# A change to a kernel

A Trainium2 kernel in raw Bass. Each change is traced through the code before it is run; then its result is given, and at the end why.

## The inputs

From the reference program:

~~~python
kernel_name = 'mk_dlrm_tower_d1_rec_r8_79d60f'
~~~

The reference program's inputs, by name, type and shape:

~~~text
dense_ctx: float32 [2048, 16]
ids: int32 [2048, 40]
tbl_0: float32 [125000, 32]
tbl_1: float32 [12500, 32]
tbl_2: float32 [1250, 32]
tbl_3: float32 [125000, 32]
tbl_4: float32 [125000, 32]
tbl_5: float32 [1000, 32]
tbl_6: float32 [125000, 32]
tbl_7: float32 [1250, 32]
tbl_8: float32 [1250, 32]
tbl_9: float32 [12500, 32]
tbl_10: float32 [1000, 32]
tbl_11: float32 [1000, 32]
tbl_12: float32 [12500, 32]
tbl_13: float32 [125000, 32]
tbl_14: float32 [1000, 32]
tbl_15: float32 [1250, 32]
tbl_16: float32 [1250, 32]
tbl_17: float32 [125000, 32]
tbl_18: float32 [125000, 32]
tbl_19: float32 [1250, 32]
tbl_20: float32 [1000, 32]
tbl_21: float32 [1000, 32]
tbl_22: float32 [12500, 32]
tbl_23: float32 [1000, 32]
tbl_24: float32 [1250, 32]
tbl_25: float32 [12500, 32]
tbl_26: float32 [12500, 32]
tbl_27: float32 [1250, 32]
tbl_28: float32 [12500, 32]
tbl_29: float32 [1000, 32]
tbl_30: float32 [1000, 32]
tbl_31: float32 [1000, 32]
tbl_32: float32 [1000, 32]
tbl_33: float32 [1250, 32]
tbl_34: float32 [1000, 32]
tbl_35: float32 [1000, 32]
tbl_36: float32 [1000, 32]
tbl_37: float32 [1000, 32]
tbl_38: float32 [1000, 32]
tbl_39: float32 [1000, 32]
W_top1: float32 [32, 512]
b_top1: float32 [512]
W_top2: float32 [512, 256]
b_top2: float32 [256]
W_top3: float32 [256, 1]
L0_rec_W: float32 [780, 32, 32]
L0_rec_dense_w: float32 [780, 16]
L0_rec_dense_b: float32 [16]
L0_rec_gamma: float32 [16]
L0_rec_beta: float32 [16]
~~~

## The kernel

This version passes the check below. Parts that the changes do not touch are left out, as marked.

~~~python
from contextlib import ExitStack
import concourse.bass as bass
from concourse import mybir
F32 = mybir.dt.float32
F32R = mybir.dt.float32r
F16 = mybir.dt.float16
BF16 = mybir.dt.bfloat16
I32 = mybir.dt.int32
ALU = mybir.AluOpType
ACT = mybir.ActivationFunctionType
AX_X = mybir.AxisListType.X
P = 128
BATCH = 2048
FIELDS = 40
E = 32
D = 16
CH = 256
NCH = BATCH // CH
BT = CH // P
R = P // E
NC = FIELDS // R
H1, H2 = 512, 256
K1 = H1 // P
K2 = H2 // P
LN_EPS = 1e-3
GROUPS = [(c, a, R if a < c else R - 1) for c in range(NC) for a in range(c + 1)]
NG = len(GROUPS)
TILE0 = [sum(n for _, _, n in GROUPS[:g]) for g in range(NG + 1)]
NT = TILE0[-1]
STEP_START = [c * (c + 1) // 2 for c in range(NC + 1)]
LOOKED = 2
SMALL = (5, 10, 11, 14, 20, 21, 23, 29)
ORDER = SMALL + tuple(f for f in range(FIELDS) if f not in SMALL)
TABLE = 1000
KT = 8
KP = TABLE // KT
HT = KT // 2
FETCHED = NC - LOOKED
T_SLOTS = 3
Q_SLOTS = 3
XT_SLOT = [0, 1, 2, 3, 0, 1, 2, 0, 1, 3]
XT_SLOTS = max(XT_SLOT) + 1
ROW_SLOTS = 4
LAG = 2
W_PIECES = [(0, 3), (3, 5), (5, 7), (7, 9), (9, 10)]
STAGED = 3
W_TILES = [(TILE0[STEP_START[c0]], TILE0[STEP_START[c1]]) for c0, c1 in W_PIECES]
DOUBLE_AT = {4: 5, 10: 6, 16: 7, 22: 8, 32: 9}
LOOK_AT = {33 + t: (0, t) for t in range(KT)} | {42 + t: (1, t) for t in range(KT)}
MASK_AT = {g - 1: at for g, at in LOOK_AT.items()}
TURN_AT = {40: 0, 49: 1, 51: 2, 0: 3, 3: 4, 9: 5, 15: 6, 21: 7, 28: 8, 31: 9}
HIGH_AT = {g + 1: c for g, c in TURN_AT.items()}
AHEAD = 3
TOWER_AT = {5: "sum", 17: "turn", 18: 0, 19: 1, 20: 2, 23: 3, 24: "wide0", 26: "wide1", 27: "last"}
NORM_AT = 7
def build(nc, ids, small_ids, iota_in, ctx_in, W_in, dw_in, w1_in, w2_in, w3_in, b2_in, rows_in, ident_in, sel_in, *rest):
    tables, out = rest[:FIELDS], rest[FIELDS]
    with ExitStack() as ctx:
        def sb(name, shape, dt):
            return ctx.enter_context(nc.sbuf_tensor(name, shape, dt))
        def sem(name):
            return ctx.enter_context(nc.semaphore(name))
# ... lines 63 to 66 left out
        xt = sb("xt", [P, XT_SLOTS, CH], F32)
        rows = sb("rows", [P, ROW_SLOTS, BT, P], F32)
        parts = sb("parts", [P, 2, 2, CH], F32R)
        ids_all = sb("ids_all", [P, NCH, FETCHED * R * BT], I32)
        look_w = sb("look_w", [P, KT, 3, P], BF16)
        iota = sb("iota", [P, KT], F32)
        ident = sb("ident", [P, P], F32)
# ... lines 74 to 76 left out
        w2 = sb("w2", [P, K1, H2], F32)
# ... lines 78 to 85 left out
        hid1 = sb("hid1", [P, K1, CH], F32)
        hid2 = sb("hid2", [P, K2, CH], F32)
        h_parts = hid2[:, 0, :]
        y_sb = zct[0:1, :]
        masks = hid1[:, :, :].rearrange("p k b -> p (k b)").bitcast(BF16).rearrange("p (s c) -> p s c", s=2)
        ids16 = hid2[:, :, :].rearrange("p k b -> p (k b)").bitcast(F16)
        raw_tables = [x[:, :, :].rearrange("p k b -> p (k b)") for x in (hid1, w2)]
        raw_ids = xt[0:NCH * LOOKED * R, 0, :].bitcast(I32)
        part_ids = xt[0:NCH * LOOKED * R, 1, 0:CH // 2].bitcast(F16)
        flat_q = q_buf[:, :, :, :].rearrange("p g r b -> p (g r b)")
        flat_dw = dw[:, :, :].rearrange("p t d -> p (t d)")
        w_raw = []
# ... lines 98 to 106 left out
        t_ps = ctx.enter_context(nc.psum_tensor("t_ps", [P, T_SLOTS, R, CH], F32))
        side_ps = ctx.enter_context(nc.psum_tensor("side_ps", [P, 2, CH], F32))
        h_ps = ctx.enter_context(nc.psum_tensor("h_ps", [P, CH], F32))
        turn_ps = side_ps[:, 0, :]
        tower_ps = side_ps[:, 1, :]
        tables_split = nc.dram_tensor("tables_split", [LOOKED, P, KT * 3 * P], BF16, kind="Internal").ap()
        ids_small = nc.dram_tensor("ids_small", [NCH * LOOKED, R * CH], F16, kind="Internal").ap()
        x_spill = nc.dram_tensor("x_spill", [2, 2, E, R, CH], F32, kind="Internal").ap()
        ids_in = sem("ids_in")
        consts_in = sem("consts_in")
        ident_loaded, dw_loaded = sem("ident_loaded"), sem("dw_loaded")
        raw_in = [sem(f"raw_in{n}") for n in range(len(W_PIECES))]
        w_high_ready, w_split = sem("w_high_ready"), sem("w_split")
        w_top_ready, w_low_ready = sem("w_top_ready"), sem("w_low_ready")
        w_in = [sem(f"w_in{n}") for n in range(len(W_PIECES))]
        neg_made, zc_filled, h_cleared, look_cleared = (sem("neg_made"), sem("zc_filled"), sem("h_cleared"),
                                                        sem("look_cleared"))
        tables_in = [sem(f"tables_in{n}") for n in range(LOOKED)]
        tables_high, tables_rest, tables_mid = sem("tables_high"), sem("tables_rest"), sem("tables_mid")
        tables_low = sem("tables_low")
        tables_out = [sem(f"tables_out{n}") for n in range(LOOKED)]
        iota_loaded, small_in, small_ready, small_out = (sem("iota_loaded"), sem("small_in"), sem("small_ready"),
                                                         sem("small_out"))
        ids16_loaded, mask_ready, looked_up = sem("ids16_loaded"), sem("mask_ready"), sem("looked_up")
        half_loaded = [sem(f"half_loaded{n}") for n in range(2)]
        gathered = [sem(f"gathered{n}") for n in range(ROW_SLOTS)]
        turned, xt_ready, high_ready = sem("turned"), sem("xt_ready"), sem("high_ready")
        less_high, parts_ready = sem("less_high"), sem("parts_ready")
# ... lines 135 to 141 left out
        y_taken, y_stored = sem("y_taken"), sem("y_stored")
        block = ctx.enter_context(nc.Block())
        NORM_STEPS = 8
        PER_SLOT = FETCHED // ROW_SLOTS * R * BT * 16
        def by_part(c):
            return raw_tables[c][0:KP, :].rearrange("p (r t e) -> p r t e", r=R, t=KT)
        def split_tables(s):
            return look_w[0:KP, :, s, :].rearrange("p t (r e) -> p r t e", r=R)
        @block.sync
        def _(sp):
            def load_ctx(k):
                sp.dma_start(zc[:, :, D:2 * D], ctx_in[k]).then_inc(ctx_loaded, 16)
            def store_y(k):
                sp.wait_ge(y_taken, k + 1)
                sp.dma_start(out[k * CH:(k + 1) * CH, :].rearrange("b o -> o b"), y_sb).then_inc(y_stored, 16)
            def send_block(k, c):
                m, n = c % 2, k * NC + c
                sp.wait_ge(parts_ready, n + 1)
                if n >= 2:
                    sp.wait_ge(x_stacked[m], 32 * (n // 2))
                for r in range(R):
                    sp.dma_start(x_spill[m, :, :, r, :].rearrange("s e b -> e s b"),
                                 parts[E * r:E * r + E, m, :, :].bitcast(F32)).then_inc(spilled[m], 16)
            def stack_block(k, c):
                m, n = c % 2, k * NC + c
                sp.wait_ge(spilled[m], R * 16 * (n // 2 + 1))
                if k:
                    last_use = STEP_START[NC - 1] + c
                    sp.wait_ge(multiplied, (k - 1) * NG + last_use + 1)
                for half in range(2):
                    sp.dma_start(x_a[64 * half:64 * half + 64, c, :, :].bitcast(F32),
                                 x_spill[m].rearrange("s e r b -> (s e) r b")).then_inc(x_stacked[m], 16)
            def load_ids16(k, c):
                n = k * LOOKED + c
                if n:
                    sp.wait_ge(mask_ready, n * KT)
                if k > 1:
                    sp.wait_ge(lay3, k - 1)
                sp.dma_start(ids16, ids_small[n:n + 1, :].to_broadcast([P, R * CH])).then_inc(ids16_loaded, 16)
            def load_half(k, c, h):
                n = k * LOOKED + c
                if n == 1:
                    sp.wait_ge(tables_out[0], 16)
                sp.wait_ge(looked_up, (n - 1) * KT + HT * (h + 1))
                sp.dma_start(look_w[:, HT * h:HT * h + HT, :, :],
                             tables_split[c, :, HT * 3 * P * h:HT * 3 * P * (h + 1)]
                             .rearrange("p (t s c) -> p t s c", t=HT, s=3)).then_inc(half_loaded[h], 16)
            sp.dma_start(ids_all[:, :, :], ids).then_inc(ids_in, 16)
            sp.dma_start(raw_ids, small_ids).then_inc(small_in, 16)
            for c in reversed(range(LOOKED)):
                for r in range(R):
                    sp.dma_start(raw_tables[c][0:KP, r * KT * E:(r + 1) * KT * E],
                                 tables[ORDER[R * c + r]].rearrange("(p t) e -> p (t e)", t=KT))\
                      .then_inc(tables_in[c], 16)
            sp.dma_start(iota[:, :], iota_in).then_inc(iota_loaded, 16)
            sp.dma_start(ident[:, :], ident_in).then_inc(ident_loaded, 16)
            def load_raw(n):
                t0, t1 = W_TILES[n]
                sp.dma_start(w_raw[n], W_in[:, t0 * E:t1 * E]).then_inc(raw_in[n], 16)
            def keep_tables(c):
                sp.wait_ge(tables_low, LOOKED - c)
                sp.dma_start(tables_split[c], look_w[:, :, :, :].rearrange("p t s c -> p (t s c)"))\
                  .then_inc(tables_out[c], 16)
            def load_w(n):
                t0, t1 = W_TILES[n]
                sp.wait_ge(w_split, n + 1)
                if n >= STAGED:
                    for m in range(STAGED):
                        sp.wait_ge(w_in[m], 128)
                size = (t1 - t0) * E
                for q in range(P // E):
                    for part in range(2):
                        sp.dma_start(w_a[64 * part:64 * part + E, t0 * P + q * size:t0 * P + (q + 1) * size].bitcast(F32),
                                     w_stage[n][E * q:E * q + E, part, :].bitcast(F32)).then_inc(w_in[n], 16)
            for n in (0, 1, 2, 4):
                load_raw(n)
            sp.wait_ge(small_ready, 1)
            sp.dma_start(ids_small.rearrange("n (r b) -> (n r) b", r=R), part_ids).then_inc(small_out, 16)
            keep_tables(1)
            sp.wait_ge(small_out, 16)
            load_ids16(0, 0)
            load_w(0)
            sp.wait_ge(w_split, 3)
            load_raw(3)
            keep_tables(0)
            load_w(1)
            load_half(0, 1, 0)
            load_ids16(0, 1)
            load_half(0, 1, 1)
            send_block(0, 0)
            stack_block(0, 0)
            load_w(2)
            load_w(3)
            sp.dma_start(dw[:, :, :], dw_in).then_inc(dw_loaded, 16)
            load_w(4)
            send_block(0, 1)
            send_block(0, 2)
            stack_block(0, 1)
            stack_block(0, 2)
            for n in range(STAGED, len(W_PIECES)):
                sp.wait_ge(w_in[n], 128)
# ... lines 243 to 247 left out
            for k in range(NCH):
                for c in range(NC):
                    if c == 8 and k + 1 < NCH:
                        load_ids16(k + 1, 0)
                    if c == 8 and k:
                        store_y(k - 1)
                    if c >= AHEAD:
                        send_block(k, c)
                        stack_block(k, c)
                    if c == 5 and k + 1 < NCH:
                        load_half(k + 1, 0, 0)
                        load_half(k + 1, 0, 1)
                if k:
                    sp.wait_ge(y_stored, 16 * k)
                    load_ctx(k)
                if k + 1 < NCH:
                    load_half(k + 1, 1, 0)
                    load_ids16(k + 1, 1)
                    load_half(k + 1, 1, 1)
                    send_block(k + 1, 0)
                    stack_block(k + 1, 0)
                    send_block(k + 1, 1)
                    send_block(k + 1, 2)
                    stack_block(k + 1, 1)
                    stack_block(k + 1, 2)
            store_y(NCH - 1)
            sp.wait_ge(y_stored, 16 * NCH)
        @block.gpsimd
        def _(pool):
            pool.wait_ge(ids_in, 16)
            for k in range(NCH):
                for j in range(FETCHED):
                    n = k * FETCHED + j
                    if n >= ROW_SLOTS:
                        pool.wait_ge(turned, n - ROW_SLOTS + 1)
                    for r in range(R):
                        for t in range(BT):
                            i = (R * j + r) * BT + t
                            pool.indirect_dma_start(
                                rows[:, j % ROW_SLOTS, t, E * r:E * r + E], None, tables[ORDER[R * (j + LOOKED) + r]],
                                bass.IndirectOffsetOnAxis(ids_all[:, k, i:i + 1], 0))\
                                .then_inc(gathered[j % ROW_SLOTS], 16)
            for m in range(ROW_SLOTS):
                pool.wait_ge(gathered[m], NCH * PER_SLOT)
        @block.scalar
        def _(act):
            copy = ACT.Copy
            def first_parts(k, c, first):
                if c < LOOKED:
                    act.wait_ge(looked_up, (k * LOOKED + c + 1) * KT)
                else:
                    act.wait_ge(turned, k * FETCHED + c - LOOKED + 1)
                before = [x for x in range(c) if XT_SLOT[x] == XT_SLOT[c]]
                if before:
                    act.wait_ge(multiplied, k * NG + STEP_START[before[-1] + 1])
                elif not first:
                    step = max(x for x in range(NC) if XT_SLOT[x] == XT_SLOT[c])
                    act.wait_ge(multiplied, k * NG - NG + STEP_START[step + 1])
                nc.scalar.activation(xt[:, XT_SLOT[c], :], turn_ps, copy).then_inc(xt_ready, 1)
                if not first or c >= 2:
                    act.wait_ge(spilled[c % 2], k * (NC // 2 * R * 16) + R * 16 * (c // 2))
                nc.scalar.activation(parts[:, c % 2, 0, :], turn_ps, copy).then_inc(high_ready, 1)
            def low_part(k, c):
                act.wait_ge(less_high, k * NC + c + 1)
                nc.scalar.activation(parts[:, c % 2, 1, :], turn_ps, copy).then_inc(parts_ready, 1)
            def split_w(n):
                act.wait_ge(raw_in[n], 16)
                nc.scalar.activation(w_stage[n][:, 0, :], w_raw[n], copy).then_inc(w_high_ready, 1)
            def double_w(c):
                cols = slice(TILE0[STEP_START[c]] * P, TILE0[STEP_START[c + 1]] * P)
                for n, (c0, c1) in enumerate(W_PIECES):
                    if c0 == c:
                        act.wait_ge(w_in[n], 128)
                nc.scalar.activation(w_a[E:2 * E, cols], w_a[0:E, cols].bitcast(F32), copy).then_inc(w_top_ready, 1)
            def take_h(k):
                act.wait_ge(summed, k * NG + NG)
                nc.scalar.activation(h_parts, h_ps[:, :], copy).then_inc(h_taken, 1)
            def tower(k, piece):
                if piece == "turn":
# ... lines 327 to 336 left out
                elif piece != "sum":
                    act.wait_ge(lay1, k * K1 + piece + 1)
                    nc.scalar.activation(hid1[:, piece, :], tower_ps, ACT.Relu).then_inc(act1, 1)
            def root(k):
                act.wait_ge(var_ready, k + 1)
                nc.scalar.activation(stat[:, 1, :], stat[:, 1, :], ACT.Sqrt).then_inc(dev_ready, 1)
            def chunk(k, first, last):
                for g in range(NG):
                    if g == LAG - 1 and not first:
                        take_h(k - 1)
                    if g in HIGH_AT and (HIGH_AT[g] >= AHEAD or not last):
                        c = HIGH_AT[g]
                        low_part(k if c >= AHEAD else k + 1, c)
                    if g in TOWER_AT and not first:
                        tower(k - 1, TOWER_AT[g])
                    if g == NORM_AT + 7 and not first:
                        root(k - 1)
                    if g in TURN_AT and (TURN_AT[g] >= AHEAD or not last):
                        c = TURN_AT[g]
                        first_parts(k if c >= AHEAD else k + 1, c, first and c >= AHEAD)
                    if g in DOUBLE_AT and first:
                        double_w(DOUBLE_AT[g])
            act.wait_ge(ident_loaded, 16)
            nc.scalar.activation(neg_ident[:, :], ident[:, :], copy, scale=-1.0).then_inc(neg_made, 1)
            act.wait_ge(small_in, 16)
            nc.scalar.activation(part_ids, raw_ids, copy).then_inc(small_ready, 1)
            for n, c in enumerate(reversed(range(LOOKED))):
                act.wait_ge(tables_in[c], R * 16)
                if n:
                    act.wait_ge(tables_out[c + 1], 16)
                else:
                    act.wait_ge(look_cleared, 1)
                nc.scalar.activation(split_tables(0), by_part(c), copy).then_inc(tables_high, 1)
                act.wait_ge(tables_rest, n + 1)
                nc.scalar.activation(split_tables(1), by_part(c), copy).then_inc(tables_mid, 1)
                for piece in ((0, 1, 2), (3, 4))[n]:
                    split_w(piece)
            for c in range(AHEAD):
                first_parts(0, c, True)
                low_part(0, c)
                for step in ((0, 1, 2), (3,), (4,))[c]:
                    double_w(step)
            chunk(0, True, False)
            act.wait_ge(consts_in, 16 * 6)
            with act.Fori(1, NCH - 1) as k:
                chunk(k, False, False)
# ... lines 383 to 388 left out
        def _(dve):
            def split_w(n):
                dve.wait_ge(w_high_ready, n + 1)
                nc.vector.tensor_tensor(w_stage[n][:, 1, :], w_raw[n], w_stage[n][:, 0, :].bitcast(F32),
                                        ALU.subtract).then_inc(w_split, 1)
            def double_w(c):
                cols = slice(TILE0[STEP_START[c]] * P, TILE0[STEP_START[c + 1]] * P)
                for n, (c0, c1) in enumerate(W_PIECES):
                    if c0 == c:
                        dve.wait_ge(w_in[n], 128)
                nc.vector.tensor_copy(w_a[96:P, cols], w_a[64:96, cols].bitcast(F32)).then_inc(w_low_ready, 1)
            def multiply(k, g, first):
# ... lines 401 to 412 left out
            def wide(ap):
                return ap.unsqueeze(2).to_broadcast([P, BT, D])
            def const(n):
                return row_consts[:, n, :].unsqueeze(1).to_broadcast([P, BT, D])
            def norm(k, n):
                def after(count):
                    dve.wait_ge(ln_step, k * NORM_STEPS + count)
                v = nc.vector
                total, var, inv = stat[:, 0, :], stat[:, 1, :], stat[:, 2, :]
                if n == 0:
                    dve.wait_ge(sum_ready, k + 1)
                    h = tower_ps[:, 0:BT * D].rearrange("p (t d) -> p t d", t=BT)
                    v.tensor_tensor(h_sb[:, :, :], h, const(0), ALU.add).then_inc(ln_step, 1)
                elif n == 1:
                    after(1)
                    v.tensor_reduce(total, h_sb[:, :, :], AX_X, ALU.add).then_inc(ln_step, 1)
                elif n == 2:
                    after(2)
                    v.tensor_scalar(total, total, 1.0 / D, None, ALU.mult).then_inc(ln_step, 1)
                elif n == 3:
                    after(3)
                    v.tensor_tensor(h_sb[:, :, :], h_sb[:, :, :], wide(total), ALU.subtract).then_inc(ln_step, 1)
                elif n == 4:
                    after(4)
                    v.tensor_tensor(sq[:, :, :], h_sb[:, :, :], h_sb[:, :, :], ALU.mult).then_inc(ln_step, 1)
                elif n == 5:
                    after(5)
                    v.tensor_reduce(var, sq[:, :, :], AX_X, ALU.add).then_inc(ln_step, 1)
                elif n == 6:
                    after(6)
                    v.tensor_scalar(var, var, 1.0 / D, LN_EPS, ALU.mult, ALU.add).then_inc(var_ready, 1)
                elif n == 7:
                    v.tensor_tensor(sq[:, :, :], h_sb[:, :, :], const(1), ALU.mult).then_inc(ln_step, 1)
                    dve.wait_ge(dev_ready, k + 1)
                    v.reciprocal(inv, var).then_inc(ln_step, 1)
                elif n == 8:
                    after(NORM_STEPS)
                    v.tensor_tensor(h_sb[:, :, :], sq[:, :, :], wide(inv), ALU.mult).then_inc(z_ready, 1)
                elif n == 9:
                    dve.wait_ge(z_ready, 2 * k + 1)
                    v.tensor_tensor(zc[:, :, 0:D], h_sb[:, :, :], const(2), ALU.add).then_inc(z_ready, 1)
            def make_mask(k, c, t):
                n = (k * LOOKED + c) * KT + t
                if t == 0:
                    dve.wait_ge(ids16_loaded, (k * LOOKED + c) * 16 + 16)
                if not isinstance(n, int) or n >= 2:
                    dve.wait_ge(looked_up, n - 1)
                nc.vector.tensor_scalar(masks[0:KP, t % 2, :], ids16[0:KP, :], iota[0:KP, t:t + 1], None,
                                        ALU.is_equal).then_inc(mask_ready, 1)
            def chunk(k, first, last):
                for g in range(NG):
                    multiply(k, g, first)
                    if NORM_AT <= g < NORM_AT + 10 and not first:
                        norm(k - 1, g - NORM_AT)
                    if g in MASK_AT and not last:
                        make_mask(k + 1, *MASK_AT[g])
                    if g in DOUBLE_AT and first:
                        double_w(DOUBLE_AT[g])
            nc.vector.memset(look_w[:, :, :, :], 0.0).then_inc(look_cleared, 1)
            nc.vector.memset(h_ps[:, :], 0.0).then_inc(h_cleared, 1)
            nc.vector.memset(zc[:, :, E:E + 1], 1.0).then_inc(zc_filled, 1)
            nc.vector.memset(zc[:, :, E + 1:P], 0.0).then_inc(zc_filled, 1)
            for n, c in enumerate(reversed(range(LOOKED))):
                dve.wait_ge(tables_high, n + 1)
                nc.vector.tensor_tensor(by_part(c), by_part(c), split_tables(0), ALU.subtract).then_inc(tables_rest, 1)
                dve.wait_ge(tables_mid, n + 1)
                nc.vector.tensor_tensor(split_tables(2), by_part(c), split_tables(1), ALU.subtract)\
                  .then_inc(tables_low, 1)
                if n == 0:
                    for piece in range(3):
                        split_w(piece)
            dve.wait_ge(iota_loaded, 16)
            dve.wait_ge(tables_low, LOOKED)
            for t in range(KT):
                make_mask(0, 0, t)
                if t in (3, 7):
                    split_w(3 + t // 4)
            for step in range(3):
                double_w(step)
            for t in range(KT):
                make_mask(0, 1, t)
            for step in range(3, 5):
                double_w(step)
            chunk(0, True, False)
            dve.wait_ge(consts_in, 16 * 6)
            with dve.Fori(1, NCH - 1) as k:
                chunk(k, False, False)
# ... lines 500 to 503 left out
        def _(pe):
            mm = nc.tensor.matmul
            def turn(k, c, first):
                j = c - LOOKED
                pe.wait_ge(gathered[j % ROW_SLOTS], k * PER_SLOT + (j // ROW_SLOTS + 1) * R * BT * 16)
                if not first or c >= 1:
                    pe.wait_ge(parts_ready, k * NC + c)
                for t in range(BT):
                    last = mm(turn_ps[:, P * t:P * t + P], rows[:, j % ROW_SLOTS, t, :], ident[:, :],
                              is_transpose=True, start=(t == 0), stop=False, skip_group_check=True)
                last.then_inc(turned, 1)
            def look_up(k, c, t, first):
                if t == 0 and not (first and c == 0):
                    pe.wait_ge(parts_ready, k * NC + c)
                if first and c == 0:
                    pe.wait_ge(tables_low, LOOKED)
                elif t % HT == 0:
                    pe.wait_ge(half_loaded[t // HT], (k * LOOKED + c) * 16)
                pe.wait_ge(mask_ready, (k * LOOKED + c) * KT + t + 1)
                for s in range(3):
                    for r in range(R):
                        last = mm(turn_ps[E * r:E * r + E, :], look_w[0:KP, t, s, E * r:E * r + E],
                                  masks[0:KP, t % 2, CH * r:CH * r + CH], start=(t == 0 and s == 0), stop=False,
                                  skip_group_check=True)
                last.then_inc(looked_up, 1)
            def take_high(k, c):
                pe.wait_ge(xt_ready, k * NC + c + 1)
                pe.wait_ge(high_ready, k * NC + c + 1)
                mm(turn_ps, neg_ident[:, :], parts[:, c % 2, 0, :], start=False, stop=True,
                   skip_group_check=True).then_inc(less_high, 1)
            def make_tiles(k, g, first):
                c, a, n = GROUPS[g]
                if g >= T_SLOTS:
                    pe.wait_ge(multiplied, k * NG + g - T_SLOTS + 1)
                elif not first:
                    before = max(x for x in range(NG) if x % T_SLOTS == g)
                    pe.wait_ge(multiplied, k * NG - NG + before + 1)
                if first and a == 0:
                    pe.wait_ge(w_top_ready, c + 1)
                    pe.wait_ge(w_low_ready, c + 1)
                if a == c:
                    pe.wait_ge(x_stacked[c % 2], k * (NC // 2 * 32) + 32 * (c // 2 + 1))
                for r in range(n):
                    tile = TILE0[g] + r
# ... lines 548 to 550 left out
            def sum_products(k, g):
                pe.wait_ge(multiplied, k * NG + g + 1)
                for r in range(GROUPS[g][2]):
                    last = mm(h_ps[E * r:E * r + D, :], dw[:, TILE0[g] + r, :], q_buf[:, g % Q_SLOTS, r, :],
                              start=(g == 0 or (g == 1 and r == R - 1)), stop=(g >= NG - 2),
                              skip_group_check=True)
                last.then_inc(summed, 1)
# ... lines 558 to 591 left out
            def tower_read(k, piece):
                if piece == "sum":
                    pe.wait_ge(ln_step, k * NORM_STEPS + 1)
                elif piece == "turn":
                    pe.wait_ge(zct_ready, k + 1)
                elif piece in ("wide0", "wide1"):
                    pe.wait_ge(act2, k * K2 + int(piece[-1]) + 1)
                elif piece == "last":
                    pe.wait_ge(y_taken, k + 1)
                else:
                    pe.wait_ge(act1, k * K1 + piece + 1)
            def chunk(k, first, last):
                for g in range(NG):
                    make_tiles(k, g, first)
                    if g >= LAG:
                        if g == LAG and first:
                            pe.wait_ge(dw_loaded, 16)
                        if g == LAG and not first:
                            pe.wait_ge(h_taken, k)
                        sum_products(k, g - LAG)
                    elif not first:
                        sum_products(k - 1, NG - LAG + g)
                    if g in HIGH_AT and (HIGH_AT[g] >= AHEAD or not last):
                        c = HIGH_AT[g]
                        take_high(k if c >= AHEAD else k + 1, c)
                    if g in TOWER_AT and not first:
                        turns = [x for x in HIGH_AT if x <= g and HIGH_AT[x] >= AHEAD]
                        pe.wait_ge(parts_ready, k * NC + (HIGH_AT[max(turns)] + 1))
                        tower(k - 1, TOWER_AT[g])
                    if g in TURN_AT and (TURN_AT[g] >= AHEAD or not last):
                        c = TURN_AT[g]
                        pieces = [x for x in TOWER_AT if x <= g]
                        if pieces and not first:
                            tower_read(k - 1, TOWER_AT[max(pieces)])
                        if c >= LOOKED:
                            turn(k if c >= AHEAD else k + 1, c, False)
                    if g in LOOK_AT and not last:
                        look_up(k + 1, *LOOK_AT[g], False)
            pe.wait_ge(ident_loaded, 16)
            pe.wait_ge(neg_made, 1)
            pe.wait_ge(zc_filled, 2)
            pe.wait_ge(h_cleared, 1)
            for c in range(AHEAD):
                if c < LOOKED:
                    for t in range(KT):
                        look_up(0, c, t, True)
                else:
                    turn(0, c, False)
                take_high(0, c)
# ... lines 641 to 645 left out
            for g in range(NG - LAG, NG):
                sum_products(NCH - 1, g)
            pe.wait_ge(h_taken, NCH)
            for piece in TOWER_AT.values():
                tower(NCH - 1, piece)
def kernel(**inputs):
    import numpy as np
    import concourse.bacc as bacc
    from concourse import mybir as mb
    from concourse.bass_utils import run_bass_kernel_spmd as run
    a = {n: np.ascontiguousarray(v) for n, v in inputs.items()}
    ids = a["ids"][:, ORDER[LOOKED * R:]].reshape(NCH, BT, P, FETCHED * R).transpose(2, 0, 3, 1)
    W, dense_w = a["L0_rec_W"], a["L0_rec_dense_w"]
    w_tiles = np.zeros((E, NT, R, E), W.dtype)
    dw_tiles = np.zeros((R, E, NT, D), dense_w.dtype)
# ... lines 661 to 672 left out
    rows = np.stack([a["L0_rec_dense_b"], a["L0_rec_gamma"], a["L0_rec_beta"]])
    arrays = {
        "ids": ids.reshape(P, NCH, FETCHED * R * BT),
        "small_ids": a["ids"][:, SMALL].reshape(NCH, CH, LOOKED * R).transpose(0, 2, 1).reshape(-1, CH),
        "iota": np.arange(P * KT, dtype=np.float32).reshape(P, KT),
        "dense_ctx": a["dense_ctx"].reshape(NCH, BT, P, D).transpose(0, 2, 1, 3),
        "W": np.concatenate([w_tiles[:, t0:t1].reshape(E, P // E, (t1 - t0) * E).transpose(1, 0, 2)
# ... lines 680 to 693 left out
    args = [nc.dram_tensor(n, v.shape, mb.dt.from_np(v.dtype), kind="ExternalInput").ap() for n, v in arrays.items()]
    out = nc.dram_tensor("out_y", (BATCH, 1), F32, kind="ExternalOutput").ap()
# ... lines 696 to 699 left out
~~~

## The check

Each version is built for the chip and then run in the instruction-level simulator with its race detector on. The run must end, and the outputs must be finite and agree with the reference within bounds. A version can fail by a data race, a semaphore race, a deadlock, NaN or inf, wrong values, a read of memory that it has not written, or a refusal by the build. The simulator fills memory that was never written with NaN and refuses most reads of bytes that still belong to an earlier tile.

## Change 1, to the kernel above

~~~diff
--- before.py
+++ after.py
@@ -28,31 +28,30 @@
 TILE0 = [sum(n for _, _, n in GROUPS[:g]) for g in range(NG + 1)]
 NT = TILE0[-1]
 STEP_START = [c * (c + 1) // 2 for c in range(NC + 1)]
-LOOKED = 2
-SMALL = (5, 10, 11, 14, 20, 21, 23, 29)
+SMALL = (5, 10, 11, 14)
 ORDER = SMALL + tuple(f for f in range(FIELDS) if f not in SMALL)
 TABLE = 1000
 KT = 8
 KP = TABLE // KT
-HT = KT // 2
-FETCHED = NC - LOOKED
+FETCHED = NC - 1
 T_SLOTS = 3
 Q_SLOTS = 3
 XT_SLOT = [0, 1, 2, 3, 0, 1, 2, 0, 1, 3]
 XT_SLOTS = max(XT_SLOT) + 1
-ROW_SLOTS = 4
+ROW_SLOT = [0, 1, 2, 3, 4, 0, 1, 2, 3]
+ROW_SLOTS = max(ROW_SLOT) + 1
 LAG = 2
 W_PIECES = [(0, 3), (3, 5), (5, 7), (7, 9), (9, 10)]
 STAGED = 3
 W_TILES = [(TILE0[STEP_START[c0]], TILE0[STEP_START[c1]]) for c0, c1 in W_PIECES]
 DOUBLE_AT = {4: 5, 10: 6, 16: 7, 22: 8, 32: 9}
-LOOK_AT = {33 + t: (0, t) for t in range(KT)} | {42 + t: (1, t) for t in range(KT)}
-MASK_AT = {g - 1: at for g, at in LOOK_AT.items()}
-TURN_AT = {40: 0, 49: 1, 51: 2, 0: 3, 3: 4, 9: 5, 15: 6, 21: 7, 28: 8, 31: 9}
+LOOK_AT = {38 + t: t for t in range(KT)}
+MASK_AT = {g - 1: t for g, t in LOOK_AT.items()}
+TURN_AT = {45: 0, 48: 1, 52: 2, 0: 3, 4: 4, 9: 5, 16: 6, 22: 7, 29: 8, 36: 9}
 HIGH_AT = {g + 1: c for g, c in TURN_AT.items()}
 AHEAD = 3
-TOWER_AT = {5: "sum", 17: "turn", 18: 0, 19: 1, 20: 2, 23: 3, 24: "wide0", 26: "wide1", 27: "last"}
-NORM_AT = 7
+TOWER_AT = {6: "sum", 19: "turn", 20: 0, 21: 1, 24: 2, 25: 3, 26: "wide0", 28: "wide1", 31: "last"}
+NORM_AT = 8
 def build(nc, ids, small_ids, iota_in, ctx_in, W_in, dw_in, w1_in, w2_in, w3_in, b2_in, rows_in, ident_in, sel_in, *rest):
     tables, out = rest[:FIELDS], rest[FIELDS]
     with ExitStack() as ctx:
@@ -89,9 +88,9 @@
         y_sb = zct[0:1, :]
         masks = hid1[:, :, :].rearrange("p k b -> p (k b)").bitcast(BF16).rearrange("p (s c) -> p s c", s=2)
         ids16 = hid2[:, :, :].rearrange("p k b -> p (k b)").bitcast(F16)
-        raw_tables = [x[:, :, :].rearrange("p k b -> p (k b)") for x in (hid1, w2)]
-        raw_ids = xt[0:NCH * LOOKED * R, 0, :].bitcast(I32)
-        part_ids = xt[0:NCH * LOOKED * R, 1, 0:CH // 2].bitcast(F16)
+        raw_tables = hid1[0:KP, :, :].rearrange("p k b -> p (k b)").rearrange("p (r t e) -> p r t e", r=R, t=KT)
+        raw_ids = xt[0:NCH * R, 0, :].bitcast(I32)
+        part_ids = xt[0:NCH * R, 1, 0:CH // 2].bitcast(F16)
         flat_q = q_buf[:, :, :, :].rearrange("p g r b -> p (g r b)")
         flat_dw = dw[:, :, :].rearrange("p t d -> p (t d)")
         w_raw = []
@@ -109,8 +108,7 @@
         h_ps = ctx.enter_context(nc.psum_tensor("h_ps", [P, CH], F32))
         turn_ps = side_ps[:, 0, :]
         tower_ps = side_ps[:, 1, :]
-        tables_split = nc.dram_tensor("tables_split", [LOOKED, P, KT * 3 * P], BF16, kind="Internal").ap()
-        ids_small = nc.dram_tensor("ids_small", [NCH * LOOKED, R * CH], F16, kind="Internal").ap()
+        ids_small = nc.dram_tensor("ids_small", [NCH, R * CH], F16, kind="Internal").ap()
         x_spill = nc.dram_tensor("x_spill", [2, 2, E, R, CH], F32, kind="Internal").ap()
         ids_in = sem("ids_in")
         consts_in = sem("consts_in")
@@ -121,14 +119,12 @@
         w_in = [sem(f"w_in{n}") for n in range(len(W_PIECES))]
         neg_made, zc_filled, h_cleared, look_cleared = (sem("neg_made"), sem("zc_filled"), sem("h_cleared"),
                                                         sem("look_cleared"))
-        tables_in = [sem(f"tables_in{n}") for n in range(LOOKED)]
+        tables_in = sem("tables_in")
         tables_high, tables_rest, tables_mid = sem("tables_high"), sem("tables_rest"), sem("tables_mid")
         tables_low = sem("tables_low")
-        tables_out = [sem(f"tables_out{n}") for n in range(LOOKED)]
         iota_loaded, small_in, small_ready, small_out = (sem("iota_loaded"), sem("small_in"), sem("small_ready"),
                                                          sem("small_out"))
         ids16_loaded, mask_ready, looked_up = sem("ids16_loaded"), sem("mask_ready"), sem("looked_up")
-        half_loaded = [sem(f"half_loaded{n}") for n in range(2)]
         gathered = [sem(f"gathered{n}") for n in range(ROW_SLOTS)]
         turned, xt_ready, high_ready = sem("turned"), sem("xt_ready"), sem("high_ready")
         less_high, parts_ready = sem("less_high"), sem("parts_ready")
@@ -142,9 +138,7 @@
         y_taken, y_stored = sem("y_taken"), sem("y_stored")
         block = ctx.enter_context(nc.Block())
         NORM_STEPS = 8
-        PER_SLOT = FETCHED // ROW_SLOTS * R * BT * 16
-        def by_part(c):
-            return raw_tables[c][0:KP, :].rearrange("p (r t e) -> p r t e", r=R, t=KT)
+        GATHERS = R * BT * 16
         def split_tables(s):
             return look_w[0:KP, :, s, :].rearrange("p t (r e) -> p r t e", r=R)
         @block.sync
@@ -171,37 +165,22 @@
                 for half in range(2):
                     sp.dma_start(x_a[64 * half:64 * half + 64, c, :, :].bitcast(F32),
                                  x_spill[m].rearrange("s e r b -> (s e) r b")).then_inc(x_stacked[m], 16)
-            def load_ids16(k, c):
-                n = k * LOOKED + c
-                if n:
-                    sp.wait_ge(mask_ready, n * KT)
+            def load_ids16(k):
+                if k:
+                    sp.wait_ge(mask_ready, k * KT)
                 if k > 1:
                     sp.wait_ge(lay3, k - 1)
-                sp.dma_start(ids16, ids_small[n:n + 1, :].to_broadcast([P, R * CH])).then_inc(ids16_loaded, 16)
-            def load_half(k, c, h):
-                n = k * LOOKED + c
-                if n == 1:
-                    sp.wait_ge(tables_out[0], 16)
-                sp.wait_ge(looked_up, (n - 1) * KT + HT * (h + 1))
-                sp.dma_start(look_w[:, HT * h:HT * h + HT, :, :],
-                             tables_split[c, :, HT * 3 * P * h:HT * 3 * P * (h + 1)]
-                             .rearrange("p (t s c) -> p t s c", t=HT, s=3)).then_inc(half_loaded[h], 16)
+                sp.dma_start(ids16, ids_small[k:k + 1, :].to_broadcast([P, R * CH])).then_inc(ids16_loaded, 16)
             sp.dma_start(ids_all[:, :, :], ids).then_inc(ids_in, 16)
             sp.dma_start(raw_ids, small_ids).then_inc(small_in, 16)
-            for c in reversed(range(LOOKED)):
-                for r in range(R):
-                    sp.dma_start(raw_tables[c][0:KP, r * KT * E:(r + 1) * KT * E],
-                                 tables[ORDER[R * c + r]].rearrange("(p t) e -> p (t e)", t=KT))\
-                      .then_inc(tables_in[c], 16)
+            for r in range(R):
+                sp.dma_start(hid1[0:KP, r, :], tables[ORDER[r]].rearrange("(p t) e -> p (t e)", t=KT))\
+                  .then_inc(tables_in, 16)
             sp.dma_start(iota[:, :], iota_in).then_inc(iota_loaded, 16)
             sp.dma_start(ident[:, :], ident_in).then_inc(ident_loaded, 16)
             def load_raw(n):
                 t0, t1 = W_TILES[n]
                 sp.dma_start(w_raw[n], W_in[:, t0 * E:t1 * E]).then_inc(raw_in[n], 16)
-            def keep_tables(c):
-                sp.wait_ge(tables_low, LOOKED - c)
-                sp.dma_start(tables_split[c], look_w[:, :, :, :].rearrange("p t s c -> p (t s c)"))\
-                  .then_inc(tables_out[c], 16)
             def load_w(n):
                 t0, t1 = W_TILES[n]
                 sp.wait_ge(w_split, n + 1)
@@ -217,26 +196,21 @@
                 load_raw(n)
             sp.wait_ge(small_ready, 1)
             sp.dma_start(ids_small.rearrange("n (r b) -> (n r) b", r=R), part_ids).then_inc(small_out, 16)
-            keep_tables(1)
             sp.wait_ge(small_out, 16)
-            load_ids16(0, 0)
+            load_ids16(0)
             load_w(0)
             sp.wait_ge(w_split, 3)
             load_raw(3)
-            keep_tables(0)
             load_w(1)
-            load_half(0, 1, 0)
-            load_ids16(0, 1)
-            load_half(0, 1, 1)
             send_block(0, 0)
             stack_block(0, 0)
             load_w(2)
+            send_block(0, 1)
             load_w(3)
             sp.dma_start(dw[:, :, :], dw_in).then_inc(dw_loaded, 16)
             load_w(4)
-            send_block(0, 1)
+            stack_block(0, 1)
             send_block(0, 2)
-            stack_block(0, 1)
             stack_block(0, 2)
             for n in range(STAGED, len(W_PIECES)):
                 sp.wait_ge(w_in[n], 128)
@@ -248,27 +222,21 @@
             for k in range(NCH):
                 for c in range(NC):
                     if c == 8 and k + 1 < NCH:
-                        load_ids16(k + 1, 0)
+                        load_ids16(k + 1)
                     if c == 8 and k:
                         store_y(k - 1)
                     if c >= AHEAD:
                         send_block(k, c)
                         stack_block(k, c)
-                    if c == 5 and k + 1 < NCH:
-                        load_half(k + 1, 0, 0)
-                        load_half(k + 1, 0, 1)
                 if k:
                     sp.wait_ge(y_stored, 16 * k)
                     load_ctx(k)
                 if k + 1 < NCH:
-                    load_half(k + 1, 1, 0)
-                    load_ids16(k + 1, 1)
-                    load_half(k + 1, 1, 1)
                     send_block(k + 1, 0)
                     stack_block(k + 1, 0)
                     send_block(k + 1, 1)
+                    stack_block(k + 1, 1)
                     send_block(k + 1, 2)
-                    stack_block(k + 1, 1)
                     stack_block(k + 1, 2)
             store_y(NCH - 1)
             sp.wait_ge(y_stored, 16 * NCH)
@@ -277,26 +245,27 @@
             pool.wait_ge(ids_in, 16)
             for k in range(NCH):
                 for j in range(FETCHED):
-                    n = k * FETCHED + j
-                    if n >= ROW_SLOTS:
-                        pool.wait_ge(turned, n - ROW_SLOTS + 1)
+                    slot = ROW_SLOT[j]
+                    before = [x for x in range(k * FETCHED + j) if ROW_SLOT[x % FETCHED] == slot]
+                    if before:
+                        pool.wait_ge(turned, before[-1] + 1)
                     for r in range(R):
                         for t in range(BT):
                             i = (R * j + r) * BT + t
                             pool.indirect_dma_start(
-                                rows[:, j % ROW_SLOTS, t, E * r:E * r + E], None, tables[ORDER[R * (j + LOOKED) + r]],
+                                rows[:, slot, t, E * r:E * r + E], None, tables[ORDER[R * (j + 1) + r]],
                                 bass.IndirectOffsetOnAxis(ids_all[:, k, i:i + 1], 0))\
-                                .then_inc(gathered[j % ROW_SLOTS], 16)
+                                .then_inc(gathered[slot], 16)
             for m in range(ROW_SLOTS):
-                pool.wait_ge(gathered[m], NCH * PER_SLOT)
+                pool.wait_ge(gathered[m], NCH * ROW_SLOT.count(m) * GATHERS)
         @block.scalar
         def _(act):
             copy = ACT.Copy
             def first_parts(k, c, first):
-                if c < LOOKED:
-                    act.wait_ge(looked_up, (k * LOOKED + c + 1) * KT)
+                if c == 0:
+                    act.wait_ge(looked_up, k * KT + KT)
                 else:
-                    act.wait_ge(turned, k * FETCHED + c - LOOKED + 1)
+                    act.wait_ge(turned, k * FETCHED + c)
                 before = [x for x in range(c) if XT_SLOT[x] == XT_SLOT[c]]
                 if before:
                     act.wait_ge(multiplied, k * NG + STEP_START[before[-1] + 1])
@@ -360,17 +329,13 @@
             nc.scalar.activation(neg_ident[:, :], ident[:, :], copy, scale=-1.0).then_inc(neg_made, 1)
             act.wait_ge(small_in, 16)
             nc.scalar.activation(part_ids, raw_ids, copy).then_inc(small_ready, 1)
-            for n, c in enumerate(reversed(range(LOOKED))):
-                act.wait_ge(tables_in[c], R * 16)
-                if n:
-                    act.wait_ge(tables_out[c + 1], 16)
-                else:
-                    act.wait_ge(look_cleared, 1)
-                nc.scalar.activation(split_tables(0), by_part(c), copy).then_inc(tables_high, 1)
-                act.wait_ge(tables_rest, n + 1)
-                nc.scalar.activation(split_tables(1), by_part(c), copy).then_inc(tables_mid, 1)
-                for piece in ((0, 1, 2), (3, 4))[n]:
-                    split_w(piece)
+            act.wait_ge(tables_in, R * 16)
+            nc.scalar.activation(split_tables(0), raw_tables, copy).then_inc(tables_high, 1)
+            split_w(0)
+            act.wait_ge(tables_rest, 1)
+            nc.scalar.activation(split_tables(1), raw_tables, copy).then_inc(tables_mid, 1)
+            for n in range(1, len(W_PIECES)):
+                split_w(n)
             for c in range(AHEAD):
                 first_parts(0, c, True)
                 low_part(0, c)
@@ -451,10 +416,10 @@
                 elif n == 9:
                     dve.wait_ge(z_ready, 2 * k + 1)
                     v.tensor_tensor(zc[:, :, 0:D], h_sb[:, :, :], const(2), ALU.add).then_inc(z_ready, 1)
-            def make_mask(k, c, t):
-                n = (k * LOOKED + c) * KT + t
+            def make_mask(k, t):
+                n = k * KT + t
                 if t == 0:
-                    dve.wait_ge(ids16_loaded, (k * LOOKED + c) * 16 + 16)
+                    dve.wait_ge(ids16_loaded, k * 16 + 16)
                 if not isinstance(n, int) or n >= 2:
                     dve.wait_ge(looked_up, n - 1)
                 nc.vector.tensor_scalar(masks[0:KP, t % 2, :], ids16[0:KP, :], iota[0:KP, t:t + 1], None,
@@ -465,32 +430,28 @@
                     if NORM_AT <= g < NORM_AT + 10 and not first:
                         norm(k - 1, g - NORM_AT)
                     if g in MASK_AT and not last:
-                        make_mask(k + 1, *MASK_AT[g])
+                        make_mask(k + 1, MASK_AT[g])
                     if g in DOUBLE_AT and first:
                         double_w(DOUBLE_AT[g])
             nc.vector.memset(look_w[:, :, :, :], 0.0).then_inc(look_cleared, 1)
             nc.vector.memset(h_ps[:, :], 0.0).then_inc(h_cleared, 1)
             nc.vector.memset(zc[:, :, E:E + 1], 1.0).then_inc(zc_filled, 1)
             nc.vector.memset(zc[:, :, E + 1:P], 0.0).then_inc(zc_filled, 1)
-            for n, c in enumerate(reversed(range(LOOKED))):
-                dve.wait_ge(tables_high, n + 1)
-                nc.vector.tensor_tensor(by_part(c), by_part(c), split_tables(0), ALU.subtract).then_inc(tables_rest, 1)
-                dve.wait_ge(tables_mid, n + 1)
-                nc.vector.tensor_tensor(split_tables(2), by_part(c), split_tables(1), ALU.subtract)\
-                  .then_inc(tables_low, 1)
-                if n == 0:
-                    for piece in range(3):
-                        split_w(piece)
+            dve.wait_ge(tables_high, 1)
+            nc.vector.tensor_tensor(raw_tables, raw_tables, split_tables(0), ALU.subtract).then_inc(tables_rest, 1)
+            split_w(0)
+            dve.wait_ge(tables_mid, 1)
+            nc.vector.tensor_tensor(split_tables(2), raw_tables, split_tables(1), ALU.subtract).then_inc(tables_low, 1)
+            split_w(1)
+            split_w(2)
             dve.wait_ge(iota_loaded, 16)
-            dve.wait_ge(tables_low, LOOKED)
+            dve.wait_ge(tables_low, 1)
             for t in range(KT):
-                make_mask(0, 0, t)
-                if t in (3, 7):
-                    split_w(3 + t // 4)
+                make_mask(0, t)
+                if t in (2, 4):
+                    split_w(2 + t // 2)
             for step in range(3):
                 double_w(step)
-            for t in range(KT):
-                make_mask(0, 1, t)
             for step in range(3, 5):
                 double_w(step)
             chunk(0, True, False)
@@ -504,22 +465,21 @@
         def _(pe):
             mm = nc.tensor.matmul
             def turn(k, c, first):
-                j = c - LOOKED
-                pe.wait_ge(gathered[j % ROW_SLOTS], k * PER_SLOT + (j // ROW_SLOTS + 1) * R * BT * 16)
+                slot = ROW_SLOT[c - 1]
+                uses = ROW_SLOT.count(slot), ROW_SLOT[:c].count(slot)
+                pe.wait_ge(gathered[slot], k * (uses[0] * GATHERS) + uses[1] * GATHERS)
                 if not first or c >= 1:
                     pe.wait_ge(parts_ready, k * NC + c)
                 for t in range(BT):
-                    last = mm(turn_ps[:, P * t:P * t + P], rows[:, j % ROW_SLOTS, t, :], ident[:, :],
+                    last = mm(turn_ps[:, P * t:P * t + P], rows[:, slot, t, :], ident[:, :],
                               is_transpose=True, start=(t == 0), stop=False, skip_group_check=True)
                 last.then_inc(turned, 1)
-            def look_up(k, c, t, first):
-                if t == 0 and not (first and c == 0):
-                    pe.wait_ge(parts_ready, k * NC + c)
-                if first and c == 0:
-                    pe.wait_ge(tables_low, LOOKED)
-                elif t % HT == 0:
-                    pe.wait_ge(half_loaded[t // HT], (k * LOOKED + c) * 16)
-                pe.wait_ge(mask_ready, (k * LOOKED + c) * KT + t + 1)
+            def look_up(k, t, first):
+                if t == 0 and not first:
+                    pe.wait_ge(parts_ready, k * NC)
+                if first:
+                    pe.wait_ge(tables_low, 1)
+                pe.wait_ge(mask_ready, k * KT + t + 1)
                 for s in range(3):
                     for r in range(R):
                         last = mm(turn_ps[E * r:E * r + E, :], look_w[0:KP, t, s, E * r:E * r + E],
@@ -623,18 +583,18 @@
                         pieces = [x for x in TOWER_AT if x <= g]
                         if pieces and not first:
                             tower_read(k - 1, TOWER_AT[max(pieces)])
-                        if c >= LOOKED:
+                        if c:
                             turn(k if c >= AHEAD else k + 1, c, False)
                     if g in LOOK_AT and not last:
-                        look_up(k + 1, *LOOK_AT[g], False)
+                        look_up(k + 1, LOOK_AT[g], False)
             pe.wait_ge(ident_loaded, 16)
             pe.wait_ge(neg_made, 1)
             pe.wait_ge(zc_filled, 2)
             pe.wait_ge(h_cleared, 1)
             for c in range(AHEAD):
-                if c < LOOKED:
+                if c == 0:
                     for t in range(KT):
-                        look_up(0, c, t, True)
+                        look_up(0, t, True)
                 else:
                     turn(0, c, False)
                 take_high(0, c)
@@ -654,7 +614,7 @@
     from concourse import mybir as mb
     from concourse.bass_utils import run_bass_kernel_spmd as run
     a = {n: np.ascontiguousarray(v) for n, v in inputs.items()}
-    ids = a["ids"][:, ORDER[LOOKED * R:]].reshape(NCH, BT, P, FETCHED * R).transpose(2, 0, 3, 1)
+    ids = a["ids"][:, ORDER[R:]].reshape(NCH, BT, P, FETCHED * R).transpose(2, 0, 3, 1)
     W, dense_w = a["L0_rec_W"], a["L0_rec_dense_w"]
     w_tiles = np.zeros((E, NT, R, E), W.dtype)
     dw_tiles = np.zeros((R, E, NT, D), dense_w.dtype)
@@ -673,7 +633,7 @@
     rows = np.stack([a["L0_rec_dense_b"], a["L0_rec_gamma"], a["L0_rec_beta"]])
     arrays = {
         "ids": ids.reshape(P, NCH, FETCHED * R * BT),
-        "small_ids": a["ids"][:, SMALL].reshape(NCH, CH, LOOKED * R).transpose(0, 2, 1).reshape(-1, CH),
+        "small_ids": a["ids"][:, SMALL].reshape(NCH, CH, R).transpose(0, 2, 1).reshape(-1, CH),
         "iota": np.arange(P * KT, dtype=np.float32).reshape(P, KT),
         "dense_ctx": a["dense_ctx"].reshape(NCH, BT, P, D).transpose(0, 2, 1, 3),
         "W": np.concatenate([w_tiles[:, t0:t1].reshape(E, P // E, (t1 - t0) * E).transpose(1, 0, 2)
~~~

### Trace

1. Hunks in order.
- Constants: LOOKED and HT go; SMALL has 4 fields; FETCHED = 9; ROW_SLOT maps 9 fetches to 5 slots; LOOK_AT, TURN_AT, TOWER_AT and NORM_AT move.
- Views: `raw_tables` lies only in `hid1`; `raw_ids` and `part_ids` shrink to 32 partitions; `tables_split` goes and `ids_small` shrinks.
- Semaphores: `tables_in` is single; `tables_out` and `half_loaded` go.
- SP: `load_half` and `keep_tables` go; `load_ids16(k)` runs once per chunk; sends and stacks move.
- Pool: slot and wait per ROW_SLOT.
- ACT: `first_parts` counts; the table-splitting startup is rewritten.
- DVE: `make_mask(k, t)`; startup splitting.
- PE: `turn`, `look_up` and the prologue.
- Host: `ids` and `small_ids` slices.

2. Shapes. `hid1` gives 4*256 = 1024 F32 per partition, which is R*KT*E = 4*8*32. Each load fills `hid1[0:KP, r, :]`, 256 wide, equal to KT*E. `small_ids` becomes (8,4,256), reshaped to (32,256); `raw_ids` is 32 by 256 and `part_ids` is 128 F32 read as 256 F16. `ids_small` [8,1024] splits into 32 by 256. ORDER[4:] has 36 fields, equal to FETCHED*R. All fit. `rows` grows by one slot, 2*128*4 = 1024 bytes per partition; the total cannot be formed.

3. Are gather slots reused safely? For k=0, j=5, slot 0, `before` is [0], so Pool waits `turned` >= 1. For k=0, j=8, slot 3, it is [3], so `turned` >= 4. For k=1, j=0, n=9, slot 0, the last use is 5, so `turned` >= 6. For k=1, j=4, slot 4, the last use is 4, so `turned` >= 5. PE for c=1 waits gathered[0] >= k*256+128; for c=6, k*256+256; for c=5 (slot 4), k*128+128. Each is the full count of eight DMAs times 16, and the next eight are issued only after the matching `turned`. `first_parts` waits `k * FETCHED + c`: c=1, k=0 gives 1, c=9 gives 9. These counts agree.

4. `look_up` and `make_mask`. Mask n >= 2 waits `looked_up` >= n-1, so the two mask halves alternate. For k=1, t=0, n=8 the wait is 7, and `ids16_loaded` >= 32 for that chunk's load... With `k * 16 + 16` and k=1 that is 32, two loads. SP's load of chunk k waits `mask_ready` >= k*KT, so old ids are already read. PE's `look_up` waits `mask_ready` >= k*KT+t+1 and at t=0 `parts_ready` >= k*NC, the end of the previous block. `look_w` is now never reloaded, so dropping `half_loaded` takes away no needed wait.

5. Does the new schedule put a tower piece inside an open group of `turn_ps`, which shares `side_ps`'s 2 KiB bank with `tower_ps`? Turns are at 0,4,9,16,22,29,36 and each high follows one group later. Tower pieces are at 6,19,20,21,24,25,26,28,31. None falls between a turn and its high, and at any g the order is high, tower, turn. Lookups 38 to 45 come after the last piece; high for c=0 is 46, turns 48 and 52 close at 49 and 53, below NG = 55. Bodies of `tower` are partly left out; the printed order keeps the groups apart.

6. SP order for deadlock. `load_ids16(k + 1)` at c == 8 waits `lay3` >= k, met by the tower piece at g=31 of chunk k; block 8 is needed at STEP_START[8] = 36. Block 8's turn is at 29, before that. The masks for the next chunk start at g=37. In the prologue `load_w(0)` needs w_split 1, which DVE issues after `tables_rest`; `load_raw(3)` follows w_split 3, made on DVE before the masks; ACT's `split_w(3)` then gets raw_in[3]. DVE's `split_w(3)` after mask 2 needs that ACT piece only. Mask 2 waits `looked_up` >= 1, and PE needs mask 0 and `tables_low`. No cycle appears.

7. Startup reuse of `hid1` by masks. DVE waits `tables_mid` (ACT's second read of `raw_tables`) and then `tables_low` before `make_mask(0, 0)`, so every table read is over. `xt` slot 1 is overwritten by `first_parts(0, 1)` only after `looked_up` >= 8, through masks, `ids16_loaded` and SP's `small_out` wait. Both are closed by those waits.

8. Waits that left with the removed ACT block. The old loop held `tables_in`, `tables_out`, `tables_rest` and, for the first pass, `act.wait_ge(look_cleared, 1)`. The new code is `act.wait_ge(tables_in, R * 16)` followed at once by `nc.scalar.activation(split_tables(0), raw_tables, copy)`. `split_tables(0)` is `look_w[0:KP, :, 0, :]`.
DVE still begins with `nc.vector.memset(look_w[:, :, :, :], 0.0).then_inc(look_cleared, 1)`, which covers those same bytes. Does anything else order the memset before the ACT write?

9. ACT's earlier waits are `ident_loaded`, `small_in` and now `tables_in`. All three are incremented by SP DMAs issued at the head of SP's stream, before SP's first printed wait, `small_ready`; none depends on DVE. ACT's whole startup is printed; the only omission inside its earlier functions is in `tower`, which does not run at startup. `look_cleared` is thus raised without any remaining printed wait. The Trainium skill's architecture page states that the engines run in parallel and meet only through semaphores, and that unsynced access to the same memory is a real hazard.

10. Would the outcome be benign by timing? The memset covers 8*3*128 = 3072 BF16 elements per partition, several microseconds at one element per cycle and 0.96 GHz, while tables arrive by DMA after a few microseconds. Either way the two writes to `look_w` are unordered, so a race detector has a pair to report: the DVE write and the ACT write. The later DVE `tables_high` wait orders only ACT's write before DVE's subtract; it does not order the memset before ACT's write. The write to `split_tables(1)` is ordered, since it follows `tables_rest` on DVE after the memset.

11. Weighing: slots, counts, bank use and SP order hold on the printed lines. The one fault is the missing `look_cleared` wait, present on every schedule at the first table split. The forecast is a data race on `look_w` between the VectorE memset and ScalarE's first split; wrong values would be only a secondary effect if the memset landed late.

Verdict before the run: it fails with a data race (chance of passing: 6 in 100).

### Result

The version failed with a data race.

~~~text
RaceCondition: Single-core race (core 0)
WRITE(look_w) without proper synchronization with prior op WRITE(look_w) which is DVE instruction #1, but this WRITE is only synchronized with DVE instructions through #0.
Prior Instruction I-3199 : DVE Memset out=[dt.uint32@look_w_set:[[1536, 128], [1, 1536]]] mode=Const constant=0  update:S[look_cleared]++1
Current Instruction I-2780 : ACT Activation wait:S[tables_in]>=64 out=[dt.bfloat16@look_w_set:[[3072, 125], [32, 4], [384, 8], [1, 32]]] in=[dt.float32@hid1_set:[[1024, 125], [1, 1024]], 0, 1, 0] func=ActivationFunctionType.Copy  update:S[tables_high]++1
~~~

## Trying a fix

Steps 8 to 11 found this fault: the message's DVE instruction #1 is the zeroing memset of `look_w`, and the ACT Activation that waits only for `tables_in` >= 64 is the first `split_tables(0)` copy, synchronized with DVE through #0. The repair supplies the dropped wait for `look_cleared` >= 1.

~~~diff
--- before.py
+++ after.py
@@ -331,4 +331,5 @@
             nc.scalar.activation(part_ids, raw_ids, copy).then_inc(small_ready, 1)
             act.wait_ge(tables_in, R * 16)
+            act.wait_ge(look_cleared, 1)
             nc.scalar.activation(split_tables(0), raw_tables, copy).then_inc(tables_high, 1)
             split_w(0)
~~~

The memset raises `look_cleared` on completion and waits for nothing, so ACT's wait orders both writes without a cycle. The third split and PE's reads follow through `tables_high`, `tables_mid` and `tables_low`. No space is added. What remains is a second fault hidden by this early stop: the moved slots, `lay3` and `mask_ready` waits, or the left-out lines of `tower` and `multiply`. The trace's counts for slots and groups hold, so passing is likelier than not. Chance of passing: 77 in 100.

The patched version passed the check.

The run confirms that the restored wait orders ScalarE's first split after VectorE's memset and that no second fault shows in the simulator; the patched version was not run on a chip. The patch cures the fault. It gives up only the overlap of the memset with that first split. On the printed lines the memset itself could go instead: the splits write every byte that `look_up` reads.

## Why change 1 failed

Two engines that write the same bytes need an order made by semaphores, by one wait or by a chain of them, even when one write begins far earlier. The rule comes from the message, and the Trainium skill's architecture page agrees. Before the change, `act.wait_ge(look_cleared, 1)` in the loop's `else` branch supplied that order.

A chip has the same hazard: a late memset would erase ACT's high parts. The memset waits for nothing and the tables arrive by DMA, so the memset would likely finish first; this was not run on a chip.

The trace in hindsight. Steps 8 and 9 decided it, by listing the waits lost with the ACT block and showing that no wait left before the first split involves DVE.

Step 10 is false in "3072 BF16 elements per partition, several microseconds at one element per cycle": the message shows the memset issued as `dt.uint32` over 1536 elements, which is 1.6 microseconds at 0.96 GHz. The verdict does not rest on it.

The patched version's pass supports steps 3, 4, 6 and 7 on slots, counts and SP order, since the patch leaves those lines alone. Step 5 rested partly on the left-out body of `tower`, and said so; the pass agrees with it as well.

To carry over. When a startup loop is flattened into straight code, list each wait in the removed loop, branch-only ones included, and check that a remaining wait or chain of waits still orders the accesses that it ordered. The second split keeps such a chain through `tables_rest`; the first split had none after the memset that raises `look_cleared`.
